# Expert phase: hidden activations rounded and their remainders taken per tile over paired PSUM banks

A Trainium2 kernel in raw Bass, reviewed for correctness before it was run.

## The reference

~~~python
import numpy as np
import jax
import jax.numpy as jnp
def _softmax(x, axis=-1):
    return jax.nn.softmax(x, axis=axis)
def _gelu(x):
    return jax.nn.gelu(x, approximate=True)
def _silu(x):
    return jax.nn.silu(x)
def _sigmoid(x):
    return jax.nn.sigmoid(x)
def _layernorm(x, axis=-1, eps=1e-05):
    m = jnp.mean(x, axis=axis, keepdims=True)
    v = jnp.var(x, axis=axis, keepdims=True)
    return (x - m) / jnp.sqrt(v + eps)
def _scatter_add(tgt, idx, src, axis=0):
    return tgt.at[idx].add(src)
def _segment_sum(src, seg, n):
    return jax.ops.segment_sum(src, seg, n)
kernel_name = 'mk_vit_tower_d1_tok_img512_r4_bef040'
def setup_inputs(seed: int=0):
    np.random.seed(seed)
    _w = jnp.asarray
    def _rec_inputs():
        import jax
        import jax.numpy as jnp
        _rk = jax.random.key(seed)
        x = -0.000147625 + 0.999875 * jax.random.normal(jax.random.fold_in(_rk, 1), (128, 3, 224, 224), jnp.float32)
        return x
    x = _rec_inputs()
    def _L0_tok_setup():
        import jax, jax.numpy as jnp
        import numpy as np
        N_PATCHES = 8
        PATCH = 28
        C = 3
        IN_D = C * PATCH * PATCH
        HID = 128
        SEQ = N_PATCHES * N_PATCHES + 1
        def _positional_embedding(seq_len, dim):
            i = np.arange(seq_len)[:, None].astype(np.float32)
            j = np.arange(dim)[None, :].astype(np.float32)
            ang = i / np.power(100000.0, j / dim)
            pe = np.where(j % 2 == 0, np.sin(ang), np.cos(ang))
            return jnp.asarray(pe, dtype=jnp.float32)
        key = jax.random.key(seed)
        k1, k2, k3, k4 = jax.random.split(key, 4)
        B = 64
        X = jax.random.normal(k1, (B, C, 224, 224), dtype=jnp.float32)
        bound = 1.0 / np.sqrt(IN_D)
        W = jax.random.uniform(k2, (HID, IN_D), minval=-bound, maxval=bound, dtype=jnp.float32)
        b = jax.random.uniform(k3, (HID,), minval=-bound, maxval=bound, dtype=jnp.float32)
        class_token = jax.random.uniform(k4, (1, HID), dtype=jnp.float32)
        pos_embed = _positional_embedding(SEQ, HID)
        return {'X': X, 'W': W, 'b': b, 'class_token': class_token, 'pos_embed': pos_embed}
    _L0_tok_all = _L0_tok_setup()
    _L0_tok_in = {k: v for k, v in _L0_tok_all.items() if k in ('W', 'b', 'class_token', 'pos_embed')}
    del _L0_tok_all
    def _L0_attn_setup():
        import jax, jax.numpy as jnp
        import numpy as np
        DIM = 128
        B, T = (32, 512)
        def _lstm(x, W_ih, W_hh, b_ih, b_hh):
            Bb, Tt, D = x.shape
            xg = jnp.einsum('btd,gd->btg', x, W_ih) + b_ih + b_hh
            xg = jnp.swapaxes(xg, 0, 1)
            def step(carry, xt):
                h, c = carry
                gates = xt + h @ W_hh.T
                i, f, g, o = jnp.split(gates, 4, axis=-1)
                i = jax.nn.sigmoid(i)
                f = jax.nn.sigmoid(f)
                g = jnp.tanh(g)
                o = jax.nn.sigmoid(o)
                c = f * c + i * g
                h = o * jnp.tanh(c)
                return ((h, c), h)
            h0 = jnp.zeros((Bb, D), dtype=x.dtype)
            (_, _), hs = jax.lax.scan(step, (h0, h0), xg)
            return jnp.swapaxes(hs, 0, 1)
        key = jax.random.key(seed)
        k_x, k_wih, k_whh, k_bih, k_bhh = jax.random.split(key, 5)
        s = 1.0 / np.sqrt(DIM)
        return {'x': jax.random.normal(k_x, (B, T, DIM), dtype=jnp.float32), 'W_ih': jax.random.uniform(k_wih, (4 * DIM, DIM), minval=-s, maxval=s, dtype=jnp.float32), 'W_hh': jax.random.uniform(k_whh, (4 * DIM, DIM), minval=-s, maxval=s, dtype=jnp.float32), 'b_ih': jax.random.uniform(k_bih, (4 * DIM,), minval=-s, maxval=s, dtype=jnp.float32), 'b_hh': jax.random.uniform(k_bhh, (4 * DIM,), minval=-s, maxval=s, dtype=jnp.float32)}
    _L0_attn_all = _L0_attn_setup()
    _L0_attn_in = {k: v for k, v in _L0_attn_all.items() if k in ('W_ih', 'W_hh', 'b_ih', 'b_hh')}
    del _L0_attn_all
    def _L0_ffn_setup():
        import jax, jax.numpy as jnp
        import numpy as np
        from jax import lax
        N_EXPERTS = 16
        TOP_K = 2
        D_MODEL = 128
        D_FF = 512
        key = jax.random.key(seed)
        ks = jax.random.split(key, 7)
        s_in = 1.0 / np.sqrt(D_MODEL)
        s_ff = 1.0 / np.sqrt(D_FF)
        x = jax.random.normal(ks[0], (2, 512, D_MODEL), dtype=jnp.float32)
        router_w = jax.random.uniform(ks[1], (N_EXPERTS, D_MODEL), jnp.float32, -s_in, s_in)
        router_b = jax.random.uniform(ks[2], (N_EXPERTS,), jnp.float32, -s_in, s_in)
        w1 = jax.random.uniform(ks[3], (N_EXPERTS, D_FF, D_MODEL), jnp.float32, -s_in, s_in)
        b1 = jax.random.uniform(ks[4], (N_EXPERTS, D_FF), jnp.float32, -s_in, s_in)
        w2 = jax.random.uniform(ks[5], (N_EXPERTS, D_MODEL, D_FF), jnp.float32, -s_ff, s_ff)
        b2 = jax.random.uniform(ks[6], (N_EXPERTS, D_MODEL), jnp.float32, -s_ff, s_ff)
        return {'x': x, 'router_w': router_w, 'router_b': router_b, 'w1': w1, 'b1': b1, 'w2': w2, 'b2': b2}
    _L0_ffn_all = _L0_ffn_setup()
    _L0_ffn_in = {k: v for k, v in _L0_ffn_all.items() if k in ('router_w', 'router_b', 'w1', 'b1', 'w2', 'b2')}
    del _L0_ffn_all
    return {'x': x, 'L0_tok_W': _L0_tok_in['W'], 'L0_tok_b': _L0_tok_in['b'], 'L0_tok_class_token': _L0_tok_in['class_token'], 'L0_tok_pos_embed': _L0_tok_in['pos_embed'], 'L0_attn_W_ih': _L0_attn_in['W_ih'], 'L0_attn_W_hh': _L0_attn_in['W_hh'], 'L0_attn_b_ih': _L0_attn_in['b_ih'], 'L0_attn_b_hh': _L0_attn_in['b_hh'], 'L0_ffn_router_w': _L0_ffn_in['router_w'], 'L0_ffn_router_b': _L0_ffn_in['router_b'], 'L0_ffn_w1': _L0_ffn_in['w1'], 'L0_ffn_b1': _L0_ffn_in['b1'], 'L0_ffn_w2': _L0_ffn_in['w2'], 'L0_ffn_b2': _L0_ffn_in['b2']}
def reference(x, L0_tok_W, L0_tok_b, L0_tok_class_token, L0_tok_pos_embed, L0_attn_W_ih, L0_attn_W_hh, L0_attn_b_ih, L0_attn_b_hh, L0_ffn_router_w, L0_ffn_router_b, L0_ffn_w1, L0_ffn_b1, L0_ffn_w2, L0_ffn_b2):
    import jax
    import jax.numpy as jnp
    def _L0_tok_ref(X, W, b, class_token, pos_embed):
        import jax, jax.numpy as jnp
        import numpy as np
        N_PATCHES = 8
        PATCH = 28
        C = 3
        IN_D = C * PATCH * PATCH
        HID = 128
        SEQ = N_PATCHES * N_PATCHES + 1
        def _positional_embedding(seq_len, dim):
            i = np.arange(seq_len)[:, None].astype(np.float32)
            j = np.arange(dim)[None, :].astype(np.float32)
            ang = i / np.power(100000.0, j / dim)
            pe = np.where(j % 2 == 0, np.sin(ang), np.cos(ang))
            return jnp.asarray(pe, dtype=jnp.float32)
        B = X.shape[0]
        patches = X.reshape(B, C, N_PATCHES, PATCH, N_PATCHES, PATCH)
        patches = patches.transpose(0, 2, 4, 1, 3, 5).reshape(B, N_PATCHES * N_PATCHES, IN_D)
        tokens = jnp.einsum('bpi,hi->bph', patches, W) + b
        cls = jnp.broadcast_to(class_token[None, :, :], (B, 1, HID))
        tokens = jnp.concatenate([cls, tokens], axis=1)
        return tokens * pos_embed[None, :, :]
    def _L0_attn_ref(x, W_ih, W_hh, b_ih, b_hh):
        import jax, jax.numpy as jnp
        import numpy as np
        DIM = 128
        B, T = (32, 512)
        def _lstm(x, W_ih, W_hh, b_ih, b_hh):
            Bb, Tt, D = x.shape
            xg = jnp.einsum('btd,gd->btg', x, W_ih) + b_ih + b_hh
            xg = jnp.swapaxes(xg, 0, 1)
            def step(carry, xt):
                h, c = carry
                gates = xt + h @ W_hh.T
                i, f, g, o = jnp.split(gates, 4, axis=-1)
                i = jax.nn.sigmoid(i)
                f = jax.nn.sigmoid(f)
                g = jnp.tanh(g)
                o = jax.nn.sigmoid(o)
                c = f * c + i * g
                h = o * jnp.tanh(c)
                return ((h, c), h)
            h0 = jnp.zeros((Bb, D), dtype=x.dtype)
            (_, _), hs = jax.lax.scan(step, (h0, h0), xg)
            return jnp.swapaxes(hs, 0, 1)
        return _lstm(x, W_ih, W_hh, b_ih, b_hh)
    def _L0_ffn_ref(x, router_w, router_b, w1, b1, w2, b2):
        import jax, jax.numpy as jnp
        import numpy as np
        from jax import lax
        N_EXPERTS = 16
        TOP_K = 2
        D_MODEL = 128
        D_FF = 512
        B, S, D = x.shape
        xt = x.reshape(-1, D)
        logits = xt @ router_w.T + router_b
        probs = jax.nn.softmax(logits, axis=-1)
        topk_p, topk_i = lax.top_k(probs, TOP_K)
        onehot = jax.nn.one_hot(topk_i, N_EXPERTS, dtype=probs.dtype)
        gates = jnp.sum(onehot * topk_p[..., None], axis=1)
        def expert_step(acc, packed):
            w1e, b1e, w2e, b2e, ge = packed
            h = jax.nn.gelu(xt @ w1e.T + b1e, approximate=False)
            y = h @ w2e.T + b2e
            return (acc + y * ge[:, None], None)
        out, _ = lax.scan(expert_step, jnp.zeros_like(xt), (w1, b1, w2, b2, gates.T))
        return out.reshape(B, S, D)
    h = _L0_tok_ref(x, L0_tok_W, L0_tok_b, L0_tok_class_token, L0_tok_pos_embed)
    h = h + _L0_attn_ref(_layernorm(h, axis=-1), L0_attn_W_ih, L0_attn_W_hh, L0_attn_b_ih, L0_attn_b_hh)
    h = h + _L0_ffn_ref(_layernorm(h, axis=-1), L0_ffn_router_w, L0_ffn_router_b, L0_ffn_w1, L0_ffn_b1, L0_ffn_w2, L0_ffn_b2)
    return h
_drawn_inputs = setup_inputs
def setup_inputs(seed=0):
    import zlib
    import numpy as np
    out = dict(_drawn_inputs(seed))
    spreads = {}
    factors = {'L0_ffn_b1': 6.86, 'L0_ffn_b2': 4.748}
    for name, (base, spread) in spreads.items():
        noise = np.random.default_rng([zlib.crc32(name.encode()), seed]).standard_normal(out[name].shape)
        drawn = base * np.exp(spread * noise) if base else spread * noise
        out[name] = jnp.asarray(drawn.astype(out[name].dtype))
    for name, factor in factors.items():
        out[name] = (out[name] * factor).astype(out[name].dtype)
    return out
~~~

## The kernel before

This version passed the check below.

Parts that the change does not touch are left out, as marked.

~~~python
from contextlib import ExitStack
import numpy as np
import concourse.bass as bass
from concourse import mybir
P = 128
B, C, IMG, GRID, HID = 128, 3, 224, 8, 128
PATCH = IMG // GRID
IN_D = C * PATCH * PATCH
T = GRID * GRID + 1
KC = IN_D // P
KREST = IN_D - KC * P
KBIAS = 64
KS = 8
E, FF = 16, 512
FC = FF // P
TOKENS = T * B
HALVES = 2
ROWS = HALVES * P
CAP = TOKENS + ROWS
TILES_B = (2 * TOKENS - E) // ROWS + E
ROW = HID + 2
EPS = 1e-5
W_SCALE = 1024.0
G_SCALE = 256.0
E_SCALE = 256.0
PIECE = 256
PIECES = E * 2 * FF // PIECE
TWICE = 16
NE = 7
UG = 8
SIZES = [8] * 6 + [6, 4, 4, 3]
EARLY_GROUPS = 6
THIN = 4
THREE = 3
EARLY = 32
SINGLE_IN, SINGLE_DOWN = 16, 5
AHEAD = 64
assert EARLY <= -(-(2 * P * sum(SIZES[:EARLY_GROUPS]) - E * (ROWS - 1)) // ROWS)
NX = 4
NPOS = 4
NP = 24
NO_ROW = float(1 << 20)
CT = 5
NO = 12
C_ID, C_TRI, C_ONE, C_IOTA, C_EBASE, C_TOK, C_BSC, C_POW, C_J = np.cumsum([0, P, P, P, UG * E, E, T, 4, 1]).tolist()
C_END = C_J + 1
def constants():
# ... lines 48 to 51 left out
    c[:, C_IOTA:C_EBASE] = np.tile(np.arange(E) - E, UG)
# ... lines 53 to 58 left out
def tower(nc, x, w, w_rest, cls, pos, w_ih, w_hh, b_ih, b_hh, rw, rb, we, b1, b2, const, out):
    F32, F16, I32 = mybir.dt.float32, mybir.dt.float16, mybir.dt.int32
    ALU, ACT, AX = mybir.AluOpType, mybir.ActivationFunctionType, mybir.AxisListType
    ctx = ExitStack()
    with ctx:
        def sb(name, shape, dt=F32):
            return ctx.enter_context(nc.sbuf_tensor(name, shape, dt))
        def sem(name):
            return ctx.enter_context(nc.semaphore(name))
        sent = nc.dram_tensor("sent", [E * CAP + ROWS, ROW], F32, kind="Internal").ap()
        back = nc.dram_tensor("back", [2 * TOKENS, HID], F32, kind="Internal").ap()
# ... lines 70 to 105 left out
        GATE_AT = (1, 0, 4, 2)
# ... lines 107 to 116 left out
        top = sb("top", [P, 2, T])
        below = sb("below", [P, UG, E])
        cand = sb("cand", [P, UG, E])
        rest = sb("rest", [P, UG, E])
        oh = sb("oh", [P, 2, UG, E])
        own = sb("own", [P, 2, UG, E])
        mask16 = sb("mask16", [P, UG, E], F16)
        rank = sb("rank", [P, UG, E])
        second = sb("second", [P, UG])
        gates = sb("gates", [P, 2, T])
        total = sb("total", [P, T])
        tag = sb("tag", [P, T, 2])
        count = sb("count", [P, E])
        slotf = sb("slotf", [P, 2, UG])
        slot_own = sb("slot_own", [P, 4, 2, UG], I32)
        tabs = sb("tabs", [P, 14, 2 * E])
        tab1 = sb("tab1", [P, 3])
        tabj = sb("tabj", [P, 2, TILES_B])
        warm = sb("warm", [P, 1])
        diagonals = sb("diagonals", [P, 2, TILES_B])
        tabi = sb("tabi", [1, 2, TILES_B], I32)
        padi = sb("padi", [1, E], I32)
        pad = sb("pad", [P, HALVES, ROW])
        arena = patches[:, :, :, :].rearrange("p q c b -> p (q c b)")
        used = [0]
        def part(words):
            used[0] += words
            return arena[:, used[0] - words:used[0]]
        xt = [part(HALVES * ROW).rearrange("p (a w) -> p a w", a=HALVES) for _ in range(4)]
        dsti = [part(HALVES).bitcast(I32) for _ in range(NO)]
        yo = [part(HALVES * HID).rearrange("p (a h) -> p a h", a=HALVES) for _ in range(NO)]
        xTs = [part(ROWS).bitcast(F16) for _ in range(2)]
        hhi = [part(FC * ROWS // 2).bitcast(F16) for _ in range(4)]
        hlo = [part(FC * ROWS // 2).bitcast(F16) for _ in range(4)]
        b2r = part(4 * HID).rearrange("p (a h) -> p a h", a=4)
        bk = [patches[:, i, 0:2 * CT, :] for i in range(NX)]
        bank = [ctx.enter_context(nc.psum_tensor(f"bank{i}", [P, 512], F32)) for i in range(8)]
        ps_tok = bank[0:2]
        ps_gate = bank[2:4]
        ps_T, ps_h, ps_logit, ps_rank = bank[4:8]
        def ps_hT(t):
            return ps_h[:, 0:P] if t < T - 1 else ps_T[:, 0:P]
        def ps_logits(a, b):
            return ps_logit[:, a * E:b * E]
        def alternates(j, single):
            return j >= single and j % 2 == 1
        def previous(j, single):
            return max([i for i in range(j) if alternates(i, single) == alternates(j, single)], default=None)
        def ps_in(j):
            return bank[6 if alternates(j, SINGLE_IN) else 0][:, 0:ROWS]
        def ps_down(j):
            return bank[4 if alternates(j, SINGLE_DOWN) else 1][:, 0:HALVES * HID]
        def ps_up(n, half):
            return bank[(3, 7, 2, 5)[2 * (n % 2) + half]]
        def ps_ranks(g, a, b):
            return (ps_rank[:, a * E:b * E] if ready(g) <= AHEAD else ps_logit[:, (UG + a) * E:(UG + b) * E])
        ps_plan = (ps_rank[:, (UG + 1) * E:], ps_logit[:, (UG + 1) * E:])
        first_in, weights_in = sem("first_in"), sem("weights_in")
        const_in = sem("const_in")
        w_in, ws_in = sem("w_in"), sem("ws_in")
        ones_in = sem("ones_in")
        setup_act = sem("setup_act")
        setup_dve = sem("setup_dve")
        x_in = [sem(f"x_in{i}") for i in range(NX)]
        x_head = [sem(f"x_head{i}") for i in range(2)]
        pos_in = [sem(f"pos_in{i}") for i in range(NPOS)]
        hi_done, lo_done, tok_done = sem("hi_done"), sem("lo_done"), sem("tok_done")
        h0_done, xn_done = sem("h0_done"), sem("xn_done")
        st1, st2, moments = sem("st1"), sem("st2"), sem("moments")
        veps_done, rstd_done, shift_done = sem("veps_done"), sem("rstd_done"), sem("shift_done")
        xT_ps, xT_hi_done, xT_lo_done = sem("xT_ps"), sem("xT_hi_done"), sem("xT_lo_done")
        gates_ps, gates_done = sem("gates_ps"), sem("gates_done")
        cab_done, c_done = sem("cab_done"), sem("c_done")
# ... lines 190 to 206 left out
        in_ps, in_hi, in_done = sem("in_ps"), sem("in_hi"), sem("in_done")
        up_ps, gelu_done, hhi_done, hlo_done = sem("up_ps"), sem("gelu_done"), sem("hhi_done"), sem("hlo_done")
        down_ps, y_done = sem("down_ps"), sem("y_done")
        tagged, dst_done = sem("tagged"), sem("dst_done")
# ... lines 211 to 215 left out
        N_FIRST, N_WEIGHTS, N_CONST = 2, 4, 3
        R_MASK, R = 12, 16
        GROUPS = len(SIZES)
        STARTS = np.cumsum([0] + SIZES).tolist()
        def slots(step, tile, steps_first=False):
            for n in range(-5, AHEAD + TILES_B + 4):
                if n <= AHEAD or steps_first:
                    step(n)
# ... lines 224 to 268 left out
        PLAN_A, PLAN_B = ready(EARLY_GROUPS - 1), ready(GROUPS - 1)
# ... lines 270 to 275 left out
        def norms(n):
            there = [k for k, t in ((0, n + 2), (1, n - 1)) if 0 <= t <= T - 1]
            return slice(there[0], there[-1] + 1) if there else None
        def normed(n):
            return (n + 3)
# ... lines 281 to 284 left out
        def patches_in(eng, t):
            eng.wait_ge(x_in[(t - 1) % NX], ((t - 1) // NX + 1) * 32)
        block = ctx.enter_context(nc.Block())
        @block.sync
        def _(sp):
# ... lines 290 to 344 left out
            def step_b(n):
                j = n + 3
                if 0 <= j <= TILES_B - 1:
                    if j == 0:
                        sp.wait_ge(tok_done, (T - 1 - 3))
# ... lines 350 to 363 left out
                j = n + 1
                if 0 <= j <= TILES_B - 1:
                    if j == 0:
                        sp.wait_ge(tok_done, (T - 1))
# ... lines 368 to 376 left out
            for q in range(NO):
                sp.wait_ge(y_out[q], 16 * HALVES * len(range(q, TILES_B, NO)))
            steps = T // CT
            def load(m):
# ... lines 381 to 394 left out
        def _(act):
# ... lines 396 to 401 left out
            act.wait_ge(w_in, 32)
            act.activation(ws[:, 0:KC - KS, :], ws[:, 0:KC - KS, :], ACT.Copy, scale=W_SCALE)
            act.activation(ws[0:KBIAS + 1, KC - KS, :], ws[0:KBIAS + 1, KC - KS, :], ACT.Copy,
                           scale=W_SCALE).then_inc(setup_act, 1)
            act.wait_ge(ws_in, 16)
            act.activation(whi[:, :, :], ws_raw, ACT.Copy, scale=W_SCALE).then_inc(setup_act, 1)
            def split(t, a, b):
                q, r = (t - 1) % NX, (t - 1) % 2
                return act.activation(xhi[r][:, a:b, :], xraw[q][:, a:b, :], ACT.Copy)
            def recurrent_weights():
                act.wait_ge(first_in, 16 * N_FIRST)
                act.wait_ge(weights_in, 16 * N_WEIGHTS)
                act.activation(wih_hi[:, :, :], wih, ACT.Copy, scale=G_SCALE)
                act.activation(whh_hi[:, :, :], whh, ACT.Copy, scale=0.5 * G_SCALE)
                act.activation(tri16[:, :], cst[:, C_TRI:C_ONE], ACT.Copy)
                act.activation(ones16[:, :], cst[:, C_ONE:C_IOTA], ACT.Copy).then_inc(setup_act, 1)
            def step(n):
                if 0 <= n <= T - 1:
# ... lines 420 to 428 left out
                if t >= 0:
                    through(act, yT_ps, t)
                    if t >= 2:
                        through(act, logit_ps, t - 2)
                    act.activation(ynT[:, t % 2, :], ps_T[:, P:2 * P], ACT.Copy).then_inc(yT_done, 1)
                t = n + 4
                halved = 1 <= t <= T - 1
# ... lines 436 to 442 left out
                if 0 <= n <= T - 1:
                    through(act, c_done, n)
                    act.activation(tc[:, :], c2, ACT.Tanh, scale=0.5).then_inc(tc_done, 1)
                    if n == T - 1:
                        act.activation(warm[:, :], cst[:, C_ONE:C_ONE + 1], ACT.Gelu)
                if halved:
                    split(t, KS // 2, KS).then_inc(hi_done, 1)
                if n == -2:
                    recurrent_weights()
                t = token_at(shifts, n)
                if t >= 0:
                    through(act, shift_done, t)
                    if t >= NP:
                        rows_sent(act, t - NP)
                    act.activation(pay[:, t % NP, 0:HID], h1[:, t, :], ACT.Identity, bias=shift2[:, t % 2:t % 2 + 1],
                                   scale=rstd[:, 1:2]).then_inc(yn_done, 1)
                t = n + 2
                if 0 <= t <= T - 1:
                    through(act, xT_ps, t)
                    if t >= 2:
                        through(act, gates_ps, t - 2)
                    act.activation(xT_hi[:, t % 2, :], ps_T[:, 0:P], ACT.Copy).then_inc(xT_hi_done, 1)
                for p in pieces_of(n):
                    act.wait_ge(ex_in[p % NE], (p // NE + 1) * 16)
                    flat_hi = ex_hi[:, :, :, :].rearrange("p e m f -> p (e m f)")
                    piece = ex_raw[:, p % NE, :]
                    act.activation(flat_hi[:, bass.ds(p * PIECE, PIECE)], piece, ACT.Copy, scale=E_SCALE)
                    act.activation(piece, piece, ACT.Copy, scale=E_SCALE).then_inc(ex_hi_done, 1)
            def gelu(n, half, e):
                act.wait_ge(up_ps, 2 * n + half + 1)
                up = ps_up(n, half)
                for i in range(2):
                    cols = slice(i * ROWS, (i + 1) * ROWS)
                    last = act.activation(up[:, cols], up[:, cols], ACT.Gelu,
                                          bias=b1s[:, bass.ds(e * FC + 2 * half + i, 1)], scale=1.0 / E_SCALE)
                last.then_inc(gelu_done, 1)
            def round_off(n, half):
                act.wait_ge(gelu_done, 2 * n + half + 1)
                if n >= 4:
                    through(act, down_ps, n - 4)
                act.activation(hhi[n % 4][:, half * 512:(half + 1) * 512], ps_up(n, half)[:, :],
                               ACT.Copy).then_inc(hhi_done, 1)
            def step_b(n):
                if 0 <= n <= TILES_B - 1:
                    tiles_planned(act, n)
                    act.reg_load(expert_of, tabi[0:1, 0, n:n + 1])
                    e = act.snap(expert_of, min_val=0, max_val=E - 1)
                    gelu(n, 0, e)
                if 0 <= n - 1 <= TILES_B - 1:
                    round_off(n - 1, 1)
                if 0 <= n <= TILES_B - 1:
                    gelu(n, 1, e)
                    round_off(n, 0)
            slots(step, step_b)
            act.wait_ge(under, 2)
            act.activation(lg[:, :, :], lg[:, :, :], ACT.Exp)
            act.activation(top[:, 1, :], top[:, 1, :], ACT.Exp).then_inc(exp_done, 1)
            for m in range(T // CT):
                q = m % NX
                act.wait_ge(bk_in[q], 16 * (m // NX + 1))
                if m == 0:
                    act.wait_ge(gate_done, 3)
                for i in range(CT):
                    t = m * CT + i
                    last = act.activation(bk[q][:, 2 * i + 1, :], bk[q][:, 2 * i + 1, :], ACT.Identity,
                                          scale=gates[:, 1, t:t + 1])
                last.then_inc(scaled_second, 1)
        @block.vector
        def _(dve):
            for q in range(NX):
                dve.memset(xraw[q][KBIAS // 2:KBIAS, KC, :], 0.0)
                dve.memset(xraw[q][KBIAS:KBIAS + 1, KC, :], 1.0).then_inc(ones_in, 1)
            dve.memset(c2, 0.0)
            dve.memset(h2_hi[:, 1, :], 0.0)
            dve.memset(h2_lo[:, 1, :], 0.0)
            dve.memset(pad[:, :, :], 0.0).then_inc(setup_dve, 1)
            dve.wait_ge(setup_dve, 1)
            dve.memset(pad[:, :, HID:HID + 1], NO_ROW)
            dve.wait_ge(setup_act, 2)
            dve.scalar_tensor_tensor(wlo[:, :, :].rearrange("p a b -> p (a b)"), ws_raw.rearrange("p a b -> p (a b)"),
                                     W_SCALE, whi[:, :, :].rearrange("p a b -> p (a b)"), ALU.mult,
                                     ALU.subtract).then_inc(setup_dve, 1)
            def constants_in():
                dve.memset(tabs[:, :, :], 0.0).then_inc(tabs_clear, 1)
                dve.wait_ge(first_in, 16 * N_FIRST)
                dve.wait_ge(weights_in, 16 * N_WEIGHTS)
                dve.tensor_copy(count[:, :], cst[:, C_EBASE:C_TOK])
                dve.tensor_copy(tag[:, :, 0], cst[:, C_TOK:C_BSC])
                dve.tensor_tensor(lbias[:, 2, :], lbias[:, 0, :], lbias[:, 1, :], ALU.add).then_inc(setup_dve, 1)
# ... lines 532 to 534 left out
                dve.scalar_tensor_tensor(wih_lo[:, :, :].rearrange("p a b -> p (a b)"),
                                         wih.rearrange("p a b -> p (a b)"), G_SCALE,
                                         wih_hi[:, :, :].rearrange("p a b -> p (a b)"), ALU.mult,
                                         ALU.subtract).then_inc(setup_dve, 1)
                dve.scalar_tensor_tensor(whh_lo[:, :, :].rearrange("p a b -> p (a b)"),
                                         whh.rearrange("p a b -> p (a b)"), 0.5 * G_SCALE,
                                         whh_hi[:, :, :].rearrange("p a b -> p (a b)"), ALU.mult,
                                         ALU.subtract).then_inc(setup_dve, 1)
            def step(n):
                t = n + 1
                if 0 <= t <= T - 1:
                    through(dve, xT_hi_done, t)
                    dve.tensor_tensor(xT_lo[:, t % 2, :], ps_T[:, 0:P], xT_hi[:, t % 2, :],
                                      ALU.subtract).then_inc(xT_lo_done, 1)
                for g in range(GROUPS):
                    if starting(g) == n:
# ... lines 551 to 598 left out
                if pre:
                    dve.wait_ge(rstd_done, normed(n))
                    if t0 >= 2:
                        through(dve, xT_ps, t0 - 2)
                    dve.tensor_scalar(xn[:, t0 % 2, :], src0, mv[:, 0, 0:1], rstd[:, 0:1], ALU.subtract,
                                      ALU.mult).then_inc(xn_done, 1)
                if 0 <= n <= T - 1:
# ... lines 606 to 612 left out
                    dve.tensor_tensor(h2_lo[:, n % 2, :], h2[:, n % 2, :], h2_hi[:, n % 2, :],
                                      ALU.subtract).then_inc(h_lo_done, 1)
                    rest_of_choice(n)
                t = token_at(shifts, n)
# ... lines 617 to 619 left out
                if 1 <= t <= T - 1:
                    q, r = (t - 1) % NX, (t - 1) % 2
                    dve.wait_ge(hi_done, t)
                    dve.tensor_tensor(xlo[r][:, :, :], xraw[q][:, 0:KS, :], xhi[r][:, :, :],
                                      ALU.subtract).then_inc(lo_done, 1)
                if n == -2:
                    constants_in()
# ... lines 627 to 636 left out
            class Group:
# ... lines 638 to 653 left out
                def find(self, k, q):
                    def most():
                        self.by(dve.tensor_reduce(self.most[k], q, AX.X, ALU.max))
                    def less():
                        self.by(dve.tensor_tensor(self.D, q, self.wide(self.most[k]), ALU.subtract))
                    def candidates():
                        self.by(dve.scalar_tensor_tensor(lines(self.K), lines(self.D), 0.0, lines(self.iota),
# ... lines 661 to 722 left out
            DATA, LEFT, RIGHT = slice(E // 2, E // 2 + E), slice(E // 2 - 1, E // 2 + E - 1), slice(E // 2 + 1, E // 2 + E + 1)
            LENGTH, ENDS, OVER, STEPS, CLIPPED, TAKEN, JUMP, JUMP_LATE, BASE_LATE = 0, 4, 5, 6, 7, 8, 9, 10, 11
            whole = [tabs[:, k, DATA].bitcast(I32) for k in (12, 13)]
            expert, offset, first_row = (tab1[:, k:k + 1] for k in range(3))
            def plan_piece(k, late):
# ... lines 728 to 730 left out
                def seen():
                    dve.wait_ge(plan_b if late else plan_a, done[late])
                def tab(row, cols=DATA):
                    return tabs[:, row, cols]
                m = TILES_B - EARLY if late else EARLY
                j0 = EARLY if late else 0
                start = cst[:, C_J:C_END]
                shift = ROWS.bit_length() - 1
                if k == 0:
                    if late:
                        by(dve.scalar_tensor_tensor(whole[0], count[:, :], float(ROWS - 1), tab(BASE_LATE), ALU.add,
                                                    ALU.subtract))
                    else:
                        dve.wait_ge(r_dve, R * EARLY_GROUPS)
                        by(dve.tensor_tensor(whole[0], count[:, :], cst[:, C_EBASE:C_TOK], ALU.subtract))
                    seen()
                    by(dve.tensor_scalar(whole[1], whole[0], shift, shift, ALU.logical_shift_right,
# ... lines 748 to 751 left out
                if k == 1:
                    if late:
                        by(dve.tensor_tensor(tab(JUMP), tab(JUMP_LATE), tab(LENGTH), ALU.subtract))
                    else:
                        by(dve.tensor_scalar(tab(JUMP), tab(LENGTH), -1.0, float(CAP), ALU.mult, ALU.add))
                if k in (1, 2):
                    for row in (2 * k - 2, 2 * k - 1):
                        by(dve.tensor_tensor(tab(row + 1), tab(row),
                                             tab(row, slice(E // 2 - 2 ** row, E // 2 + E - 2 ** row)), ALU.add))
                        seen()
                if k == 3:
# ... lines 763 to 765 left out
                    by(dve.tensor_reduce(expert, tab(OVER), AX.X, ALU.add))
                    seen()
                if k == 4:
                    by(dve.tensor_reduce(offset, tab(STEPS), AX.X, ALU.add))
                    seen()
                    by(dve.tensor_scalar(first_row, offset, start,
                                         tabs[:, TAKEN if late else CLIPPED, E // 2 - (0 if late else 1):
                                              E // 2 + (1 if late else 0)], ALU.add, ALU.add))
                    seen()
                if k == 5:
                    if late:
                        dve.wait_ge(plan_read, 1)
                    for a, column in enumerate((expert, first_row)):
                        dve.tensor_scalar(diagonals[:, a, 0:m], cst[:, C_ID:C_ID + m], column, None,
                                          ALU.mult).then_inc(plan_diagonals, 1)
                if k == 6:
                    dve.wait_ge(plan_ps, 1 + late)
                    dve.tensor_copy(tabj[:, :, j0:j0 + m],
                                    ps_plan[late][:, 0:2 * m].rearrange("p (a j) -> p a j", a=2)
                                    ).then_inc(plan_read, 1)
                    dve.wait_ge(plan_read, 1 + late)
                    by(dve.tensor_scalar(tabi[:, 0, j0:j0 + m], tabj[0:1, 0, j0:j0 + m], float(E - 1), None, ALU.min))
                    dve.tensor_scalar(tabi[:, 1, j0:j0 + m], tabj[0:1, 1, j0:j0 + m], float(E * CAP), None,
                                      ALU.min).then_inc(late_done if late else early_done, 1)
                    seen()
                    dve.tensor_scalar(tabj[:, 0, j0:j0 + m], tabj[:, 0, j0:j0 + m], float(E - 1), -float(E), ALU.min,
                                      ALU.add).then_inc(late_done if late else early_done, 1)
                if k == 7 and not late:
                    by(dve.tensor_scalar(tab(CLIPPED), tab(ENDS), float(EARLY * ROWS), None, ALU.min))
                    seen()
                    by(dve.tensor_tensor(tab(TAKEN), tab(CLIPPED), tab(CLIPPED, LEFT), ALU.subtract))
                    seen()
                    by(dve.scalar_tensor_tensor(tab(JUMP_LATE), tab(TAKEN, RIGHT), float(CAP), tab(TAKEN), ALU.add,
                                                ALU.subtract))
                    by(dve.tensor_tensor(tab(BASE_LATE), cst[:, C_EBASE:C_TOK], tab(TAKEN), ALU.add))
                    seen()
            def remainder(n, half):
                dve.wait_ge(hhi_done, 2 * n + half + 1)
                cols = slice(half * 512, (half + 1) * 512)
                dve.tensor_tensor(hlo[n % 4][:, cols], ps_up(n, half)[:, :], hhi[n % 4][:, cols],
                                  ALU.subtract).then_inc(hlo_done, 1)
            def step_b(n):
                j = n + 1
                if 0 <= j <= TILES_B - 1:
                    through(dve, in_ps, j)
                    if j >= 2:
                        dve.wait_ge(up_ps, 2 * (j - 2) + 2)
                    dve.tensor_copy(xTs[j % 2][:, 0:ROWS], ps_in(j)).then_inc(in_hi, 1)
                j = n - 3
                if 0 <= j <= TILES_B - 1:
                    through(dve, down_ps, j)
                    dve.wait_ge(b2_in[j % 4], (j // 4 + 1) * 16)
                    if j >= NO:
                        dve.wait_ge(y_out[j % NO], j // NO * 16 * HALVES)
                    dve.scalar_tensor_tensor(yo[j % NO], ps_down(j).rearrange("p (a h) -> p a h", a=HALVES),
                                             1.0 / E_SCALE,
                                             b2r[:, j % 4, :].unsqueeze(1).to_broadcast([P, HALVES, HID]), ALU.mult,
                                             ALU.add).then_inc(y_done, 1)
                j = n + 1
                if 0 <= j <= TILES_B - 1:
                    through(dve, in_hi, j)
                    dve.tensor_tensor(xTs[j % 2][:, ROWS:2 * ROWS], ps_in(j), xTs[j % 2][:, 0:ROWS],
                                      ALU.subtract).then_inc(in_done, 1)
                j = n - 1
                if 0 <= j <= TILES_B - 1:
                    remainder(j, 0)
                if 0 <= n <= TILES_B - 1:
                    tiles_planned(dve, n)
                    dve.wait_ge(xt_in[n % 4], (n // 4 + 1) * 16)
                    if n >= NO:
                        dve.wait_ge(y_out[n % NO], n // NO * 16 * HALVES)
                    dve.scalar_tensor_tensor(dsti[n % NO], xt[n % 4][:, :, HID + 1], tabj[:, 0, n:n + 1],
                                             xt[n % 4][:, :, HID], ALU.not_equal, ALU.add).then_inc(dst_done, 1)
                if 0 <= j <= TILES_B - 1:
                    remainder(j, 1)
                if n == TILES_B // 2:
                    below_most()
            def below_most():
                dve.tensor_tensor(lg[:, :, :], lg[:, :, :], top[:, 0, :].unsqueeze(2).to_broadcast([P, T, E]),
                                  ALU.subtract).then_inc(under, 1)
                dve.tensor_tensor(top[:, 1, :], top[:, 1, :], top[:, 0, :], ALU.subtract).then_inc(under, 1)
            slots(step, step_b)
            dve.wait_ge(exp_done, 1)
            dve.tensor_reduce(total[:, :], lg[:, :, :], AX.X, ALU.add).then_inc(gate_done, 1)
            dve.wait_ge(gate_done, 1)
            dve.reciprocal(gates[:, 0, :], total[:, :]).then_inc(gate_done, 1)
            dve.wait_ge(gate_done, 2)
            dve.tensor_tensor(gates[:, 1, :], top[:, 1, :], gates[:, 0, :], ALU.mult).then_inc(gate_done, 1)
            dve.wait_ge(gate_done, 3)
            for m in range(T // CT):
                q = m % NX
                dve.wait_ge(bk_in[q], 16 * (m // NX + 1))
                for i in range(CT):
                    t = m * CT + i
                    ins = dve.scalar_tensor_tensor(h1[:, t, :], bk[q][:, 2 * i, :], gates[:, 0, t:t + 1],
                                                   h1[:, t, :], ALU.mult, ALU.add)
                ins.then_inc(add_a, 1)
                through(dve, add_a, m)
                through(dve, scaled_second, m)
                here = h1[:, m * CT:(m + 1) * CT, :]
                dve.tensor_tensor(here, here, bk[q].rearrange("p (i k) h -> p i k h", k=2)[:, :, 1, :],
                                  ALU.add).then_inc(add_b, 1)
        @block.gpsimd
        def _(pool):
            sends = send_slots()
            def step(n):
                for piece in pieces_of(n - 1):
                    through(pool, ex_hi_done, piece)
                    flat_hi = ex_hi[:, :, :, :].rearrange("p e m f -> p (e m f)")
                    flat_lo = ex_lo[:, :, :, :].rearrange("p e m f -> p (e m f)")
                    here = bass.ds(piece * PIECE, PIECE)
                    pool.tensor_tensor(flat_lo[:, here], ex_raw[:, piece % NE, :], flat_hi[:, here],
                                       ALU.subtract).then_inc(ex_lo_done, 1)
                both = norms(n)
                if both and n <= AHEAD:
# ... lines 881 to 915 left out
            def step_b(n):
                j = n - 3
                if 0 <= j <= TILES_B - 1:
                    through(pool, dst_done, j)
                    through(pool, y_done, j)
# ... lines 921 to 926 left out
        def _(pe):
            pe.wait_ge(setup_act, 1)
            ident = cst[:, C_ID:C_TRI]
            def project(t, a, b):
                bank_of, q, r = ps_tok[t % 2][:, 0:HID], (t - 1) % NX, (t - 1) % 2
                for c in range(a, b):
                    if c < KS:
                        parts = [(l[r][:, c, :], w_[:, c, :]) for l, w_ in ((xhi, whi), (xhi, wlo), (xlo, whi))]
                    else:
                        rows = slice(0, P if c < KC else KBIAS + 1)
                        parts = [(xraw[q][rows, c, :], ws[rows, c - KS, :])]
                    for k, (l, w_) in enumerate(parts):
                        last = pe.matmul(bank_of, l, w_, start=(c == KS and k == 0), stop=(c == KS - 1 and k == 2))
                return last
            def step(n):
# ... lines 942 to 1037 left out
                for g in range(GROUPS):
                    if ready(g) == n > AHEAD:
                        rank_of(g)
                for late in (False, True):
                    if n == (PLAN_B if late else PLAN_A) + 5:
                        m = TILES_B - EARLY if late else EARLY
                        pe.wait_ge(plan_diagonals, 2 + 2 * late)
                        for a in range(2):
                            last = pe.matmul(ps_plan[late][:, a * m:(a + 1) * m], cst[:, C_ONE:C_IOTA],
                                             diagonals[:, a, 0:m], start=(a == 0), stop=(a == 1),
                                             skip_group_check=True)
                        last.then_inc(plan_ps, 1)
            expert = [pe.alloc_register(f"expert{i}") for i in range(4)]
            def step_b(n):
                j = n + 1
                if 0 <= j <= TILES_B - 1:
                    pe.wait_ge(xt_in[j % 4], (j // 4 + 1) * 16)
                    if j == 0:
                        through(pe, h0_done, T - 1)
                    if previous(j, SINGLE_IN) is not None:
                        through(pe, in_done, previous(j, SINGLE_IN))
                    elif j > 0:
                        pe.wait_ge(plan_read, 2)
                    for a in range(HALVES):
                        last = pe.transpose(ps_in(j)[:, a * P:(a + 1) * P], xt[j % 4][:, a, 0:HID], ident)
                    last.then_inc(in_ps, 1)
                if 0 <= n <= TILES_B - 1:
                    tiles_planned(pe, n)
                    if n == 0:
                        pe.wait_ge(ex_lo_done, PIECES)
                    pe.reg_load(expert[n % 4], tabi[0:1, 0, n:n + 1])
                    e = pe.snap(expert[n % 4], min_val=0, max_val=E - 1)
                    through(pe, in_done, n)
                    x_hi, x_lo = xTs[n % 2][:, 0:ROWS], xTs[n % 2][:, ROWS:2 * ROWS]
                    for half in range(2):
                        if n >= 2:
                            pe.wait_ge(hlo_done, 2 * (n - 2) + half + 1)
                        elif half == 0:
                            through(pe, gates_done, T - 2 + n)
                        elif n == 0:
                            g = max(k for k in range(GROUPS) if ready(k) <= AHEAD)
                            pe.wait_ge(r_dve, g * R + R_MASK + 2)
                            pe.wait_ge(plan_read, 1)
                        else:
                            through(pe, h1_done, T - 2)
                        for i in range(2):
                            c = 2 * half + i
                            for k, (w_, r) in enumerate(((ex_hi, x_hi), (ex_hi, x_lo), (ex_lo, x_hi))):
                                w1 = w_[:, bass.ds(e, 1), 0, c * P:(c + 1) * P].rearrange("p a f -> p (a f)")
                                last = pe.matmul(ps_up(n, half)[:, i * ROWS:(i + 1) * ROWS], w1, r,
                                                 start=(k == 0), stop=(k == 2))
                        last.then_inc(up_ps, 1)
                j = n - 2
                if 0 <= j <= TILES_B - 1:
                    e = pe.snap(expert[j % 4], min_val=0, max_val=E - 1)
                    pe.wait_ge(hlo_done, 2 * j + 2)
                    if previous(j, SINGLE_DOWN) is not None:
                        through(pe, y_done, previous(j, SINGLE_DOWN))
                    elif j > 0:
                        through(pe, h1_done, T - 1)
                        through(pe, yT_done, T - 1)
                    for c in range(FC):
                        for k, (h_, w_) in enumerate(((hhi, ex_hi), (hlo, ex_hi), (hhi, ex_lo))):
                            w2 = w_[:, bass.ds(e, 1), 1, c * HID:(c + 1) * HID].rearrange("p a f -> p (a f)")
                            for a in range(HALVES):
                                h = h_[j % 4][:, c * ROWS + a * P:c * ROWS + (a + 1) * P]
                                last = pe.matmul(ps_down(j)[:, a * HID:(a + 1) * HID], h, w2,
                                                 start=(c == 0 and k == 0 and a == 0), stop=(c == FC - 1 and k == 2),
                                                 skip_group_check=True)
                    last.then_inc(down_ps, 1)
            slots(step, step_b)
def kernel(**inputs):
    import concourse.bacc as bacc
    from concourse.bass_utils import run_bass_kernel_spmd as run
    a = {k: np.asarray(v) for k, v in inputs.items()}
    def whole(v):
        return np.ascontiguousarray(v)
    x = a["x"].reshape(B, C, GRID, PATCH, GRID, PATCH).transpose(2, 4, 1, 3, 5, 0)
    w = a["L0_tok_W"].T
    w1 = a["L0_ffn_w1"].transpose(2, 0, 1)
    w2 = a["L0_ffn_w2"].reshape(E, HID, FC, P).transpose(3, 0, 2, 1)
    arrays = {
        "x": whole(x).reshape((T - 1) * IN_D, B),
        "w": whole(w[:KC * P]).reshape(P, KC, HID),
        "w_rest": whole(np.concatenate([w[KC * P:], np.zeros((KBIAS - KREST, HID), np.float32),
                                        a["L0_tok_b"].reshape(1, HID)])),
        "cls": whole(a["L0_tok_class_token"]).reshape(HID),
        "pos": whole(a["L0_tok_pos_embed"]),
        "w_ih": whole(a["L0_attn_W_ih"].reshape(4, HID, HID).transpose(2, 0, 1)),
        "w_hh": whole(a["L0_attn_W_hh"].reshape(4, HID, HID).transpose(2, 0, 1)),
        "b_ih": whole(a["L0_attn_b_ih"].reshape(4, HID).T),
        "b_hh": whole(a["L0_attn_b_hh"].reshape(4, HID).T),
# ... lines 1130 to 1137 left out
    args = {k: nc.dram_tensor(f"in_{k}", list(v.shape), mybir.dt.from_np(v.dtype), kind="ExternalInput").ap()
            for k, v in arrays.items()}
    out = nc.dram_tensor("out_tower", [B, T, HID], mybir.dt.float32, kind="ExternalOutput").ap()
# ... lines 1141 to 1144 left out
~~~

## The change

The expert loop splits each tile's GELU output into an fp16 high part and an fp16 remainder, and did so one 512-column half at a time on the scalar and vector engines. This version lays PSUM out as four two-bank tensors, so that the two halves of a tile are adjacent. One activation and one subtraction then cover all 1024 columns. The semaphores `hhi_done` and `hlo_done` count once per tile instead of twice, which saves two instructions and their fixed cost per tile.

~~~diff
--- before.py
+++ after.py
@@ -149,9 +149,11 @@
         hhi = [part(FC * ROWS // 2).bitcast(F16) for _ in range(4)]
         hlo = [part(FC * ROWS // 2).bitcast(F16) for _ in range(4)]
         b2r = part(4 * HID).rearrange("p (a h) -> p a h", a=4)
         bk = [patches[:, i, 0:2 * CT, :] for i in range(NX)]
-        bank = [ctx.enter_context(nc.psum_tensor(f"bank{i}", [P, 512], F32)) for i in range(8)]
+        pair = [ctx.enter_context(nc.psum_tensor(f"pair{i}", [P, 1024], F32)) for i in range(4)]
+        bank = [pair[i][:, k * 512:(k + 1) * 512] for i, k in
+                ((2, 0), (2, 1), (1, 0), (0, 0), (3, 0), (1, 1), (3, 1), (0, 1))]
         ps_tok = bank[0:2]
         ps_gate = bank[2:4]
         ps_T, ps_h, ps_logit, ps_rank = bank[4:8]
         def ps_hT(t):
@@ -475,25 +477,21 @@
                     cols = slice(i * ROWS, (i + 1) * ROWS)
                     last = act.activation(up[:, cols], up[:, cols], ACT.Gelu,
                                           bias=b1s[:, bass.ds(e * FC + 2 * half + i, 1)], scale=1.0 / E_SCALE)
                 last.then_inc(gelu_done, 1)
-            def round_off(n, half):
-                act.wait_ge(gelu_done, 2 * n + half + 1)
+            def round_off(n):
+                act.wait_ge(gelu_done, 2 * n + 2)
                 if n >= 4:
                     through(act, down_ps, n - 4)
-                act.activation(hhi[n % 4][:, half * 512:(half + 1) * 512], ps_up(n, half)[:, :],
-                               ACT.Copy).then_inc(hhi_done, 1)
+                act.activation(hhi[n % 4], pair[n % 2][:, :], ACT.Copy).then_inc(hhi_done, 1)
             def step_b(n):
                 if 0 <= n <= TILES_B - 1:
                     tiles_planned(act, n)
                     act.reg_load(expert_of, tabi[0:1, 0, n:n + 1])
                     e = act.snap(expert_of, min_val=0, max_val=E - 1)
                     gelu(n, 0, e)
-                if 0 <= n - 1 <= TILES_B - 1:
-                    round_off(n - 1, 1)
-                if 0 <= n <= TILES_B - 1:
                     gelu(n, 1, e)
-                    round_off(n, 0)
+                    round_off(n)
             slots(step, step_b)
             act.wait_ge(under, 2)
             act.activation(lg[:, :, :], lg[:, :, :], ACT.Exp)
             act.activation(top[:, 1, :], top[:, 1, :], ACT.Exp).then_inc(exp_done, 1)
@@ -798,13 +796,11 @@
                     by(dve.scalar_tensor_tensor(tab(JUMP_LATE), tab(TAKEN, RIGHT), float(CAP), tab(TAKEN), ALU.add,
                                                 ALU.subtract))
                     by(dve.tensor_tensor(tab(BASE_LATE), cst[:, C_EBASE:C_TOK], tab(TAKEN), ALU.add))
                     seen()
-            def remainder(n, half):
-                dve.wait_ge(hhi_done, 2 * n + half + 1)
-                cols = slice(half * 512, (half + 1) * 512)
-                dve.tensor_tensor(hlo[n % 4][:, cols], ps_up(n, half)[:, :], hhi[n % 4][:, cols],
-                                  ALU.subtract).then_inc(hlo_done, 1)
+            def remainder(n):
+                through(dve, hhi_done, n)
+                dve.tensor_tensor(hlo[n % 4], pair[n % 2][:, :], hhi[n % 4], ALU.subtract).then_inc(hlo_done, 1)
             def step_b(n):
                 j = n + 1
                 if 0 <= j <= TILES_B - 1:
                     through(dve, in_ps, j)
@@ -827,18 +823,16 @@
                     dve.tensor_tensor(xTs[j % 2][:, ROWS:2 * ROWS], ps_in(j), xTs[j % 2][:, 0:ROWS],
                                       ALU.subtract).then_inc(in_done, 1)
                 j = n - 1
                 if 0 <= j <= TILES_B - 1:
-                    remainder(j, 0)
+                    remainder(j)
                 if 0 <= n <= TILES_B - 1:
                     tiles_planned(dve, n)
                     dve.wait_ge(xt_in[n % 4], (n // 4 + 1) * 16)
                     if n >= NO:
                         dve.wait_ge(y_out[n % NO], n // NO * 16 * HALVES)
                     dve.scalar_tensor_tensor(dsti[n % NO], xt[n % 4][:, :, HID + 1], tabj[:, 0, n:n + 1],
                                              xt[n % 4][:, :, HID], ALU.not_equal, ALU.add).then_inc(dst_done, 1)
-                if 0 <= j <= TILES_B - 1:
-                    remainder(j, 1)
                 if n == TILES_B // 2:
                     below_most()
             def below_most():
                 dve.tensor_tensor(lg[:, :, :], lg[:, :, :], top[:, 0, :].unsqueeze(2).to_broadcast([P, T, E]),
@@ -1070,9 +1064,9 @@
                     through(pe, in_done, n)
                     x_hi, x_lo = xTs[n % 2][:, 0:ROWS], xTs[n % 2][:, ROWS:2 * ROWS]
                     for half in range(2):
                         if n >= 2:
-                            pe.wait_ge(hlo_done, 2 * (n - 2) + half + 1)
+                            through(pe, hlo_done, n - 2)
                         elif half == 0:
                             through(pe, gates_done, T - 2 + n)
                         elif n == 0:
                             g = max(k for k in range(GROUPS) if ready(k) <= AHEAD)
@@ -1089,9 +1083,9 @@
                         last.then_inc(up_ps, 1)
                 j = n - 2
                 if 0 <= j <= TILES_B - 1:
                     e = pe.snap(expert[j % 4], min_val=0, max_val=E - 1)
-                    pe.wait_ge(hlo_done, 2 * j + 2)
+                    through(pe, hlo_done, j)
                     if previous(j, SINGLE_DOWN) is not None:
                         through(pe, y_done, previous(j, SINGLE_DOWN))
                     elif j > 0:
                         through(pe, h1_done, T - 1)
~~~

## The check

The check is the build for the chip, then a run in the instruction-level simulator with its race detector on. The run must end, and the outputs must be finite and agree with the reference within bounds. The ways it can end:

A. it passes
B. a data race: two accesses to the same memory (SBUF, PSUM or DRAM) that nothing orders, a PSUM bank conflict among them
C. a semaphore race: a wait that different increments can meet, or an increment or clear that is not ordered with a wait and can change what the wait sees
D. deadlock or hang: instructions wait on each other for ever, whether the build finds the cycle, the simulator stops, or the run times out
E. NaN or inf turns up in an output or on the way
F. wrong values: finite, but they differ from the reference by more than the check allows
G. a read of memory that was never written or still holds another tile's data, or an access out of bounds
H. the build refuses the kernel: no space, an operand or instruction that the hardware rules do not allow, or a check of the builder such as low-precision accumulation
I. the chip stops the program with an error

## The review, before the run

**Bank layout.** `ps_up` picks `bank[(3, 7, 2, 5)[2 * (n % 2) + half]]`. In the new list, bank 3 is (0,0), bank 7 is (0,1), bank 2 is (1,0) and bank 5 is (1,1). An even tile therefore fills `pair[0]` in column order, and an odd tile fills `pair[1]`. `pair[n % 2][:, :]` is half 0 followed by half 1, which matches the old `hhi` columns `half * 512:(half + 1) * 512`. The eight (i, k) entries are all distinct. Four tensors of 4 KiB fill the 16 KiB partition, so nothing aliases.

**Matmul outputs.** Each up matmul writes 256 fp32 columns at offset 0, 256, 512 or 768 of a pair, so none crosses a 2 KiB bank. The start flag clears bits over one bank only, per the Trainium skill (PSUM page). Sharing an allocation between two banks changes no accumulation group.

**Operands.** `bank[i]` is now a sliced access pattern rather than a tensor handle. Visible uses only slice it further or rearrange a slice, as the code already does with `arena` and `xt`. `hhi[n % 4]` is 512 words viewed as fp16, so it is [128, 1024] and equals the PSUM operand's shape. The scalar and vector instructions now span two banks. The Trainium skill (advanced engine details) says trn2 reads several PSUM banks in one instruction. The subtraction has only one PSUM input.

**Counts.** The scalar engine raises `hhi_done` once per n, and the vector engine waits `through(dve, hhi_done, n)`, that is n + 1. `hlo_done` also rises once per n. All its visible waits were converted: `through(pe, hlo_done, n - 2)` before the up matmuls and `through(pe, hlo_done, j)` before the down ones. `gelu_done` still rises twice per tile, and `round_off` waits for 2n + 2, which covers both halves.

**PSUM ordering.**
- The up matmuls of tile n signal `up_ps`, and the scalar engine runs GELU in place after that.
- It copies after `gelu_done`, and the vector engine subtracts after `hhi_done`.
- The tensor engine rewrites the pair at n + 2 only after `hlo_done` for n. No two engines share a bank.
- The first two tiles keep their guards on the recurrent phase's banks: `gates_done`, `r_dve`, `plan_read` and `h1_done`. The scalar engine touches a bank only after the guarded matmul.

**SBUF reuse.** `hhi[n % 4]` is overwritten after `through(act, down_ps, n - 4)`. That down group itself waited for `hlo_done`, so the vector engine's old read is also finished. `hlo[n % 4]` inherits the same order through `hhi_done`. The later `bk` loads over the arena follow all `y_out` waits, which follow all down groups.

**Deadlock.** Every changed wait depends on the same or an earlier program point.
- The old `remainder(n - 1, 0)` already needed `round_off(n - 1, 0)`, which came after `gelu(n - 1, 1)`. The merged remainder needs that same point.
- The old second half needed `gelu(n, 0)` first, and that dependence is gone.
- Up matmuls of tile n need the remainder of n - 2, issued in vector step n - 1. That step needs the transpose of tile n, from tensor step n - 1, and the down group of n - 4, from tensor step n - 2. Both precede the waiter.
- The remainder now comes before `dsti`, and nothing on the path to `hhi_done(n - 1)` needs `dst_done(n)`.

**Numerics.** The same fp32 values are rounded to fp16 and subtracted element by element, so the results do not change.

**Least trust.** The bank declaration deserves it. Omitted code could need a tensor handle or an old `hlo_done` count. An accumulation-group check keyed by tensor, not bank, would see `ps_tok`'s two groups as one. Nothing visible suggests any of these.

Chances: A 0.89, B 0.02, C 0.01, D 0.02, E 0.01, F 0.01, G 0.01, H 0.03, I 0.00.

Forecast: A.

## The result

The version passed the check. It also gave the right result on a Trainium2 chip.

## Why

The version holds because three things changed together: where the banks lie, what the semaphores count, and which instruction waits for which.

**Bank order.** `ps_up` still reads `bank[(3, 7, 2, 5)[2 * (n % 2) + half]]`. The new list puts bank 3 at (0, 0), bank 7 at (0, 1), bank 2 at (1, 0) and bank 5 at (1, 1). The up matmuls of chunk c = 2 * half + i write pair column half * 512 + i * 256, which is c * 256. The down matmuls read `h_[j % 4]` at `c * ROWS + a * P`, with ROWS = 256, so one copy of the whole pair lands where the reader looks. Plain numbering would have broken this. With banks 0 and 1 in `pair[0]`, the copy for an even tile would have read the transpose and down banks (not run).

**Completeness before the copy.** The two GELU halves of a tile raise `gelu_done` to 2n + 1 and then 2n + 2. `act.wait_ge(gelu_done, 2 * n + 2)` covers both. A leftover target of 2n + 1 would have left no wait between half 1's writes and the copy (not run).

**Counts.** TILES_B is (16640 - 16) // 256 + 16 = 80. `hhi_done` and `hlo_done` now reach 80 instead of 160. The waits became `through(dve, hhi_done, n)`, `through(pe, hlo_done, n - 2)` and `through(pe, hlo_done, j)`. The body of `through` is left out, but its use on other semaphores that rise once per tile fits a target of index + 1.

One old wait left in place would have hung; this case was not run.
- On the tensor engine, `pe.wait_ge(hlo_done, 2 * j + 2)` for j = 1 stands in step 3 and asks for 4. The transpose of tile 5 stands in step 4, after it.
- On the vector engine, the wait for that transpose stands early in step 4, and `remainder(3)`, the fourth increment, comes after it.
- The tensor engine would then wait for `remainder(3)`, and the vector engine would wait for a transpose behind that wait.

**PSUM reuse.** The up matmuls of tile n overwrite the pair of tile n - 2. They wait for the single subtraction that reads both banks, and that subtraction waits for the copy. While that subtraction runs, the scalar engine cannot be on the same pair, because tile n's up matmuls have not started; so merging two banks into one operand puts no two engines on one bank at once. Tiles 0 and 1 keep their old guards on each of the four banks.

**SBUF reuse.** `hhi[n % 4]` is rewritten after `through(act, down_ps, n - 4)`. That down group waited for its `hlo_done`, so the vector engine had also finished reading the buffer.

**Progress.** In the old scalar stream, `round_off(n, 0)` came after `gelu(n, 1)`. The merged `round_off(n)` sits at that point and adds no wait on another engine. The merged `remainder` stands where half 0's stood. The up matmuls of tile n need vector step n - 1, which needs tensor work from step n - 1 at the latest.

**Operands and numerics.** The build accepted slices in place of whole bank tensors, and both runs accepted reads that span two banks. Each element meets the same fp16 rounding and the same subtraction as before.

**Not settled.** No run with one part undone is shown, so the slips above are reasoned from the code. Nothing shown measures the time saved. The lines left out could not be traced, though the passing check includes them.

## On a chip

The Trainium skill (PSUM page) says the hardware does not arbitrate two engines on one bank and quadrant, and raises an error and can give wrong data. In the expert loop as printed, semaphores order the three engines' accesses to the two pairs that the up matmuls fill, and the chip run gave the right result, which also covers the two-bank reads. How often it was run, and how fast, is not shown.

## The review in hindsight

The forecast was right. The step that decided it was the pair of checks on the layout and the counts: "An even tile therefore fills `pair[0]` in column order", and "All its visible waits were converted". Those are the two places where this change could most easily have failed.

The deadlock step also held, because it compared the merged instruction's place with the old order: "The merged remainder needs that same point" is, in substance, what the scalar engine's old sequence shows.

Two points were thinner than they could be. "No two engines share a bank" means at the same time; it is supported by the waits listed before it, but the other pair's traffic was not spelled out. The layout step compared `hhi` with its old columns and did not follow them to the down matmuls' `c * ROWS + a * P`, which is the read that finally matters. The doubts about tensor handles and group checks were fairly left open, and the build and the runs closed them.

## What to carry to other kernels

When two half-size steps are merged into one, list every wait on the semaphores they raise and recompute each target with the new count, because one old target can stop the engines. When buffers are made adjacent so that one instruction spans them, write out which column each producer fills and which column each consumer reads. Then check that the merged instruction stands no later in its engine's order than its earliest consumer can bear, and that whoever reuses the memory waits for the whole merged read.
